# A change to a kernel

A Trainium2 kernel in raw Bass. Each change is traced through the code before it is run; then its result is given, and at the end why.

## The inputs

From the reference program:

~~~python
kernel_name = 'mk_pixart_resid_d1_seqx_r8_8ba66b'
~~~

The reference program's inputs, by name, type and shape:

~~~text
x: float32 [128, 64, 128]
cond_1024: float32 [128, 128]
ctx_1024: float32 [128, 64, 128]
L0_xcond_attn1_wq: float32 [128, 1024]
L0_xcond_attn1_wk: float32 [128, 1024]
L0_xcond_attn1_wv: float32 [128, 1024]
L0_xcond_attn1_wo: float32 [1024, 128]
L0_xcond_attn1_bo: float32 [128]
L0_xcond_attn2_wq: float32 [128, 1024]
L0_xcond_attn2_wk: float32 [128, 1024]
L0_xcond_attn2_wv: float32 [128, 1024]
L0_xcond_attn2_wo: float32 [1024, 128]
L0_xcond_attn2_bo: float32 [128]
L0_xcond_ff_w1: float32 [128, 1024]
L0_xcond_ff_b1: float32 [1024]
L0_xcond_ff_w2: float32 [512, 128]
L0_xcond_ff_b2: float32 [128]
L0_xcond_norm1_w: float32 [128, 256]
L0_xcond_norm1_b: float32 [256]
L0_xcond_norm2_w: float32 [128, 256]
L0_xcond_norm2_b: float32 [256]
L0_xcond_norm3_w: float32 [128, 256]
L0_xcond_norm3_b: float32 [256]
L0_ffn_wqkv: float32 [24, 128]
L0_ffn_w1: float32 [8, 704, 128]
L0_ffn_w2: float32 [8, 128, 352]
~~~

## The kernel

This version passes the check below. Parts that the changes do not touch are left out, as marked.

~~~python
from contextlib import ExitStack
from itertools import count
import concourse.bass as bass
from concourse import mybir
F32 = mybir.dt.float32
F32R = mybir.dt.float32r
U32 = mybir.dt.uint32
ALU = mybir.AluOpType
ACT = mybir.ActivationFunctionType
AX_X = mybir.AxisListType.X
P = 128
EPS = 1e-5
def pixart_block_moe(nc, t_in, out):
    x_d, cond_d, ctx_d = t_in["x"], t_in["cond_1024"], t_in["ctx_1024"]
    B, S, D = x_d.shape
    assert D == P and ctx_d.shape[1] == S == 64
    INNER = t_in["L0_xcond_attn1_wq"].shape[1]
    DH = 64
    H = INNER // DH
    HG = 8
    HH = HG // 2
    DFF = t_in["L0_xcond_ff_w2"].shape[0]
    FT = DFF // P
    E, F2, _ = t_in["L0_ffn_w1"].shape
    F = F2 // 2
    CT = 512
    NT = CT // P
    NC = B * S // CT
# ... lines 29 to 49 left out
    WS = 2 * F + 3 * P
# ... lines 51 to 54 left out
    with ctx:
        def sem(name):
            return ctx.enter_context(nc.semaphore(name))
        def sb(name, shape, dt=F32, where=ctx):
            return where.enter_context(nc.sbuf_tensor(name, shape, dt))
        ident = sb("ident", [P, P])
# ... lines 61 to 99 left out
        hr = tb_hr[:, 0:CT]
        tb3 = sb("tb3", [1, 4, TMX])
        n1 = CT * (GROUPS[0][1] - GROUPS[0][0]) // P
        tb1 = tb_hr[0:1, 0:E * n1].rearrange("p (e n) -> p e n", e=E)
# ... lines 104 to 116 stand in the diff
            b_o = sa("b_o", [P, 2, D])
            b_1 = sa("b_1", [P, 2 * FT])
            b_2 = sa("b_2", [P, 1])
            with ExitStack() as working:
# ... lines 121 to 138 stand in the diff
                st = sw("st", [P, NT, 6])
                lv = [sw(f"lv{k}", [P, 8 if k else 12, NT]) for k in range(4)]
                rt_o = sw("rt_o", [P, NT, E])
                mx = sw("mx", [P, 2, HG])
                sm = sw("sm", [P, NT, HG])
# ... lines 144 to 157 stand in the diff
                condT = sg("condT", [P, B])
                emb = sg("emb", [B, 3, 2 * D])
                ones = sg("ones", [1, P])
        with ExitStack() as phase_b:
# ... lines 162 to 168 stand in the diff
            wt = sbb("wt", [P, 2, 2 * F])
            wd = sbb("wd", [P, 2, 3 * P])
            ux = sbb("ux", [P, 2, 3 * P])
            yo = sbb("yo", [P, TB, D])
            tg = sbb("tg", [P, TB], U32)
# ... lines 174 to 180 stand in the diff
        ld_m, ld_n = sem("ld_m"), sem("ld_n")
        ld_b = sem("ld_b")
        su_pe, su_act, su_dve = sem("su_pe"), sem("su_act"), sem("su_dve")
        emb_w = sem("emb_w")
        ld_x, ld_c, ld_xa, ld_xn, ld_y1 = sem("ld_x"), sem("ld_c"), sem("ld_xa"), sem("ld_xn"), sem("ld_y1")
# ... lines 186 to 193 stand in the diff
        backf = sem("backf")
        y1_done, y2_done, u_done, x1_done = sem("y1_done"), sem("y2_done"), sem("u_done"), sem("x1_done")
# ... lines 196 to 203 left out
        ff_done, gel, glu, glu_hi, glu_lo = sem("ff_done"), sem("gel"), sem("glu"), sem("glu_hi"), sem("glu_lo")
# ... lines 205 to 228 left out
        def mm3(ps, w, m, first=True, last=True, add=False):
            for n, (i, j) in enumerate([(1, 0), (0, 1), (0, 0)]):
                mm = nc.tensor.matmul(ps, w(i), m(j), start=(first and n == 0), stop=(last and n == 2))
            return mm
        def f32(ap):
            return ap.bitcast(F32)
        FK = [(k, min(P, F - k * P)) for k in range(3)]
        assert sum(w for k, w in FK) == F
        WEf = WE[:].rearrange("p e f -> p (e f)")
        SR = [psum[i] for i in range(4)]
# ... lines 239 to 249 stand in the diff
            return SR[n % 4] if n < N1 else [psum[i] for i in (0, 1, 2, 4)][(n - N1) % 4]
        t_of = {t: n for n, t in enumerate(tiles)}
# ... lines 252 to 254 left out
        places = [(NC + 1, 0, HG)] * 2 + [(i, u, h) for i in (NC + 1, NC + 2) for u in range(4) for h in range(HG + 1) if (i, u) != (NC + 1, 0)]
# ... lines 256 to 276 left out
        def ok(c):
            return not isinstance(c, int) or 0 <= c < NC
        def first(c):
            return isinstance(c, int) and c == 0
        def c_last(c):
            return isinstance(c, int) and c == NC - 1
        def live(i, u):
            return ok(i) if u < 2 else ok(i - 1)
        def before(i, u):
            return (i, u - 1) if u else (i - 1, 3)
        def after(i, u):
            return (i, u + 1) if u < 3 else (i + 1, 0)
        def seq(i, u):
            if first(i):
                return u
            if isinstance(i, int) and i == NC:
                return 4 * NC - 4 + u
            return 4 * i - 2 + u
# ... lines 295 to 299 left out
            for i in range(NC - 1, NC + 3):
                body(i)
# ... lines 302 to 321 stand in the diff
                  ((None, 3, "place", pl_out),))
        def place_at(c):
            return (1, 2) if isinstance(c, int) and c > NC - 3 else (4, 5)
        def misc_free(i, u):
            return [(done, i - lag + 1) for _, lag, _, done in STAGES[u] if ok(i - lag)]
# ... lines 327 to 338 left out
        def _(sp):
            sp.dma_start(rawc[:], cond_d).then_inc(ld_n, 16)
            def load_norm(n, done):
                sp.dma_start(rawn[:, n, :], t_in[f"L0_xcond_norm{n + 1}_w"]).then_inc(done, 16)
                sp.dma_start(brow[:, n, :], t_in[f"L0_xcond_norm{n + 1}_b"].unsqueeze(0)).then_inc(done, 16)
            def store_emb(lo, hi):
                last = t_of[("E", hi - 1)]
                sp.wait_ge(su_act, last + 1)
                sp.wait_ge(su_dve, last + 1)
                sp.dma_start(emb_s[:, lo * 2 * D:hi * 2 * D], emb[:, lo:hi, :].rearrange("p n k -> p (n k)")).then_inc(emb_w, 16)
            load_norm(0, ld_n)
            sp.dma_start(x_in[:], x_v[0]).then_inc(ld_x, 16)
# ... lines 351 to 357 stand in the diff
            load_attention(0)
            for n in (1, 2):
# ... lines 360 to 364 left out
            sp.dma_start(raw1[:], t_in["L0_xcond_ff_w1"]).then_inc(ld_m, 16)
            sp.dma_start(raw2[:], t_in["L0_xcond_ff_w2"].rearrange("(t p) n -> p t n", p=P)).then_inc(ld_m, 16)
            sp.dma_start(rawr[:], t_in["L0_ffn_wqkv"]).then_inc(ld_m, 16)
            for a in range(2):
                sp.dma_start(b_o[:, a, :], t_in[f"L0_xcond_attn{a + 1}_bo"].partition_broadcast(P)).then_inc(ld_b, 16)
            sp.dma_start(b_1[:], t_in["L0_xcond_ff_b1"].rearrange("(t p) -> p t", p=P), allow_slow_non_contiguous=True).then_inc(ld_b, 16)
            sp.dma_start(b_2[:], t_in["L0_xcond_ff_b2"].unsqueeze(1)).then_inc(ld_b, 16)
# ... lines 372 to 381 left out
            def load_experts(lo, hi):
                for e in range(lo, hi):
# ... lines 384 to 386 left out
                    sp.dma_start(raw_1[:, r, 0:5, :], t_in["L0_ffn_w1"][e, 0:5 * P, :].rearrange("(j p) n -> p j n", p=P)).then_inc(ld_e[r], 16)
                    sp.dma_start(raw_1[0:2 * F - 5 * P, r, 5, :], t_in["L0_ffn_w1"][e, 5 * P:2 * F, :]).then_inc(ld_e[r], 16)
                    sp.dma_start(raw_2[:, r, :], t_in["L0_ffn_w2"][e]).then_inc(ld_e[r], 16)
# ... lines 390 to 544 left out
        def _(pe):
            pe.wait_ge(consts, 3)
            pe.wait_ge(identity, 2)
            def setup(lo, hi):
                for n, tile in enumerate(tiles):
                    if lo <= n < hi:
                        setup_tile(n, tile)
            def setup_tile(n, tile):
                ps = setup_bank(n)
                if n >= 4:
                    pe.wait_ge(su_dve, n - 3)
                if tile[0] == "T":
                    _, a, k, g = tile
# ... lines 558 to 572 stand in the diff
                elif tile[0] == "C":
                    pe.wait_ge(ld_n, 48)
                    mm = nc.tensor.transpose(ps[:, 0:B], rawc[:], ident[:])
                else:
                    pe.wait_ge(su_dve, t_of[("C",)] + 1)
# ... lines 578 to 580 left out
                    mm = nc.tensor.matmul(ps[:, 0:2 * D], ones[:], brow[:, tile[1], :], start=False, stop=True)
                mm.then_inc(su_pe, 1)
            def wait(w):
                pe.wait_ge(*w)
            def keys(i, u, h, bank):
                a, g = divmod(u, 2)
                if a == 0:
                    pe.wait_ge(hx_lo[0], i + 1)
                else:
# ... lines 590 to 638 stand in the diff
                    mm = nc.tensor.transpose(bank[:, k * P:(k + 1) * P], src(k), ident[:])
                mm.then_inc(done, 1)
# ... lines 641 to 646 left out
            def glu_up(c, f):
# ... lines 648 to 651 left out
                elif c_last(c):
                    pe.wait_ge(glu, n - 1)
                elif not (isinstance(n, int) and n < 1):
                    pe.wait_ge(glu, n)
                for bank, col in zip(glu_banks(c, f), (f * P, DFF + f * P)):
                    mm = mm3(bank[:], lambda k: W1[:, k, col:col + P], lambda k: h3[:, k, :])
                mm.then_inc(ff_done, 1)
            def glu_down(c, f):
                pe.wait_ge(glu_lo, FT * c + f + 1)
                mm3(psF[:], lambda k: W2[:, k, f, :], lambda k: glu_buffers(c, f)[1][:, k, :], first=f == 0, last=f == FT - 1).then_inc(f2_done, 1)
            def router(c):
                for t in range(NT):
                    mm = nc.tensor.matmul(psM[:, t * 3 * E:(t + 1) * 3 * E], hr[:, t * P:(t + 1) * P], WR[:], start=True, stop=True)
                mm.then_inc(rm_done, 1)
            def place(c):
                bank = psM
# ... lines 668 to 675 left out
                nc.tensor.matmul(bank[:, 0:NT * E], allone[:], mc[:].rearrange("p t e -> p (t e)"), start=False, stop=True).then_inc(pl_done, 1)
# ... lines 677 to 681 left out
            def expert_turn(e):
                r = e % RAWS
                if e == 0:
                    pe.wait_ge(sub_done, 4 * seq(NC - 1, 3) + 4)
                    pe.wait_ge(glu, FT * (NC - 2))
                pe.wait_ge(ld_e[r], 48 * (e // RAWS + 1))
                bank = expert_bank(e, 0)
                for j in range(4):
                    mm = nc.tensor.transpose(bank[:, j * P:(j + 1) * P], raw_1[:, r, j, :], ident[:])
                mm.then_inc(eu_pe, 1)
                bank = expert_bank(e, 1)
                nc.tensor.transpose(bank[:, 0:P], raw_1[:, r, 4, :], ident[:])
                nc.tensor.transpose(bank[:, P:P + 64], raw_1[0:64, r, 5, :], ident[0:64, 0:64])
                mm = nc.tensor.transpose(bank[:, P + 64:2 * P + 64], raw_2[:, r, 0:P], ident[:])
                mm.then_inc(eu_pe, 1)
                bank = expert_bank(e, 2)
                nc.tensor.transpose(bank[:, 0:P], raw_2[:, r, P:2 * P], ident[:])
                mm = nc.tensor.transpose(bank[0:F - 2 * P, P:2 * P], raw_2[:, r, 2 * P:F], ident[:])
                mm.then_inc(eu_pe, 1)
            bA, bG, bX, bY = (psum[3], psum[0]), (psum[4], psum[1]), psum[5], psum[7]
            def turn_x(n, r, nth):
# ... lines 703 to 705 left out
                nc.tensor.transpose(bX[:, 0:P], xr[:, r, 0:D], ident[:]).then_inc(xt_pe, 1)
            def up(n, r):
                b = r % 2
                used = None if isinstance(n, int) and n < 2 else n - 2
                if isinstance(n, int) and n - GLU_TILE in (0, 1):
                    pe.wait_ge(glu, FT * NC - 1 + n - GLU_TILE)
# ... lines 712 to 720 left out
            def half_up(bank, r, at):
                for k, w in FK:
                    mm = nc.tensor.matmul(bank[0:w, k * P:(k + 1) * P], wt[:, r % 2, at + k * P:at + k * P + w], xT[:, r % 2, :], start=True, stop=True)
                mm.then_inc(up_pe, 1)
            def down(n, r):
# ... lines 726 to 729 left out
                for k, w in FK:
                    mm = nc.tensor.matmul(bY[:, 0:D], ux[0:w, r % 2, k * P:(k + 1) * P], wd[0:w, r % 2, k * P:(k + 1) * P],
                                          start=k == 0, stop=k == 2)
                mm.then_inc(y_pe, 1)
# ... lines 734 to 750 left out
            def slot(i, u):
                here, last, then = live(i, u), live(*before(i, u)), live(*after(i, u))
# ... lines 753 to 772 stand in the diff
                    bank = banks[j % len(banks)]
# ... lines 774 to 783 stand in the diff
                        pe.wait_ge(f2_out, i - 2)
                    if kind == "v":
                        values(i, u, x, bank)
# ... lines 787 to 794 stand in the diff
                            wait(w)
                        stage(i - lag)
# ... lines 797 to 806 left out
                for h in range(HG):
# ... lines 808 to 822 left out
                    if u == 2 and h == 3 and ok(i - 2) and not c_last(i - 2):
                        if here:
                            pe.wait_ge(sub_done, 4 * seq(i, u) + 4)
# ... lines 826 to 834 left out
                    if glu_here and h in (1, 3, 5):
                        if here and h == 1:
                            pe.wait_ge(sub_done, 4 * seq(i, u) + 4)
# ... lines 838 to 840 left out
                    if u == 3 and ok(i - 3) and h == place_at(i - 3)[0]:
                        for w in misc_free(li, lu):
                            wait(w)
                        place(i - 3)
                    fill(i, u, h)
                    if at_glu(i, u, h):
# ... lines 847 to 865 stand in the diff
            tiles_pe(START[2] - 1, last=True)
        @block.scalar
        def _(act):
            def copy(o, i):
                return nc.scalar.activation(o, i, ACT.Copy)
            def setup(lo, hi):
                for n, tile in enumerate(tiles):
                    if lo <= n < hi:
                        setup_copy(n, tile)
            def setup_copy(n, tile):
                ps = setup_bank(n)
                act.wait_ge(su_pe, n + 1)
                if tile[0] == "T":
                    _, a, k, g = tile
                    op = copy(wT[a][k][:, 4 * g:4 * g + 2, :].rearrange("p a b -> p (a b)"), ps[:, 0:2 * P])
# ... lines 881 to 889 stand in the diff
                    op = copy(condT[:, 0:B // 2], ps[:, 0:B // 2])
                else:
                    op = copy(emb[:, tile[1], D:2 * D], ps[:, D:2 * D])
                op.then_inc(su_act, 1)
# ... lines 894 to 906 stand in the diff
            def ln_hi(c, k):
                act.wait_ge(hx[k], c + 1)
                if k != 2:
                    copy(hr if k == 3 else hf[k][:], ln_bank(c, k)[:]).then_inc(hx_hi[k], 1)
                if k in (0, 2):
                    copy((hk if k == 0 else h3)[:, 0, :], ln_bank(c, k)[:]).then_inc(hx_hi[k], 1)
            def glu_act(c, f):
# ... lines 914 to 922 left out
                nc.scalar.activation(glu_buffers(c, f)[0], glu_banks(c, f)[1][:], ACT.Gelu, bias=b_1[:, FT + f:FT + f + 1]).then_inc(gel, 1)
            def glu_split(c, f):
                n = FT * c + f
                act.wait_ge(glu, n + 1)
                if not (isinstance(n, int) and n < 1):
                    act.wait_ge(f2_done, n - 1 if c_last(c) and f else n)
                gate, halves = glu_buffers(c, f)
                copy(halves[:, 0, :], gate).then_inc(glu_hi, 1)
# ... lines 931 to 936 left out
            def out_glu(c):
                act.wait_ge(f2_done, FT * c + FT)
                if not first(c):
                    act.wait_ge(rt_done, c)
                nc.scalar.activation(oT[:], psF[:], ACT.Identity, bias=b_2[:, 0:1]).then_inc(f2_out, 1)
            def mix_out(c):
                act.wait_ge(rm_done, c + 1)
                copy(oT[:, 0:NT * 3 * E], psM[:, 0:NT * 3 * E]).then_inc(mix_cp, 1)
# ... lines 945 to 947 left out
            def rows_copy(c):
                act.wait_ge(nrm[3], c + 1)
                copy(rows[:, 1, :, 0:D], rows[:, 0, :, 0:D]).then_inc(rw_cp, 1)
# ... lines 951 to 953 left out
            def expert_copy(e):
                if e == 0:
                    act.wait_ge(st_xn, 16 * NC)
                for k, (lo, hi) in enumerate(((0, 4 * P), (4 * P, 2 * F + P), (2 * F + P, WS))):
                    act.wait_ge(eu_pe, 3 * e + k + 1)
                    copy(WE[:, e, lo:hi], psS[(3 * e + k) % 2][:, 0:hi - lo]).then_inc(eu_act, 1)
            def context(c):
                act.wait_ge(cx, c + 1)
                copy(cT[:, 0, :], psM[:]).then_inc(cx_hi, 1)
            bA, bX, bY = (psum[3], psum[0]), psum[5], psum[7]
            def copy_x(n, r):
# ... lines 965 to 967 left out
                copy(xT[:, r % 2, :], bX[:, 0:P]).then_inc(xt_cp, 1)
# ... lines 969 to 973 left out
            def copy_a(n, r):
                if not (isinstance(n, int) and n < 2):
                    act.wait_ge(up_pe, 2 * n - 3)
                copy(wt[:, r % 2, 0:F], WEf[:, bass.ds(place_of(r), F)]).then_inc(wa_cp, 1)
# ... lines 978 to 996 left out
            def fill(i, u, h):
                for n in tiles_at(i, u, h):
                    if n == 0:
                        act.wait_ge(tb_done, 1)
                        act.wait_ge(eu_act, 3 * E)
                        act.wait_ge(o_done[1], NC)
# ... lines 1003 to 1006 left out
            def tiles_act(d, last=False):
                for r in range(TB):
                    step_act(TB * d + r, r, d if r >= 1 else d - 1, last and r == TB - 1)
            def slot(i, u):
# ... lines 1011 to 1025 stand in the diff
                             (0, 3, router_exp), (8, -1, lambda c: ln_hi(c, 0))),
                         3: ((3, 3, gate_exp),)}[u]
                for h in range(HG + 1):
# ... lines 1029 to 1038 left out
                    if h < HG and then:
                        keys_hi(*after(i, u), h, bank_of(i, u, "k", h))
# ... lines 1041 to 1052 stand in the diff
            act.wait_ge(ld_b, 64)
            rounds(act, lambda i: [slot(i, u) for u in range(4)])
# ... lines 1055 to 1062 left out
        def _(dve):
# ... lines 1064 to 1067 left out
            def setup(lo, hi):
                for n, tile in enumerate(tiles):
                    if lo <= n < hi:
                        setup_rest(n, tile)
            def setup_rest(n, tile):
                ps = setup_bank(n)
                dve.wait_ge(su_act, n + 1)
# ... lines 1075 to 1084 stand in the diff
                    op = tensor(lo, ps[:].rearrange("p (a b) -> p a b", a=4), f32(hi), ALU.subtract)
                elif tile[0] == "R":
                    op = nc.vector.tensor_copy(WR[:, 2 * E:], ps[:, 2 * E:3 * E])
                elif tile[0] == "C":
                    op = nc.vector.tensor_copy(condT[:, B // 2:], ps[:, B // 2:B])
                else:
                    op = nc.vector.tensor_scalar(emb[:, tile[1], 0:D], ps[:, 0:D], 1.0, None, ALU.add)
                op.then_inc(su_dve, 1)
            def heads(ap):
                return ap.rearrange("p (h k) -> p h k", h=HG)
# ... lines 1095 to 1113 stand in the diff
                    nc.vector.bn_stats(s[:, t, :], src[:, t, :]).then_inc(stat[k], 1)
                dve.wait_ge(stat[k], z + 4)
                me, M2e, mo, M2o = s[:, :, 1], s[:, :, 2], s[:, :, 4], s[:, :, 5]
                tensor(v[:, 0, :], me, mo, ALU.add).then_inc(stat[k], 1)
                tensor(v[:, 1, :], me, mo, ALU.subtract).then_inc(stat[k], 1)
# ... lines 1119 to 1141 left out
            def ln1_mod(c):
# ... lines 1143 to 1150 left out
                tensor(h1[:], h1[:], mod[:, :, D:2 * D], ALU.add).then_inc(mods[0], 1)
            def ln_lo(c, k):
                dve.wait_ge(hx_hi[k], 2 * c + 2 if k == 0 else c + 1)
                dst = hk if k == 0 else h3
                tensor(dst[:, 1, :], ln_bank(c, k)[:], f32(dst[:, 0, :]), ALU.subtract).then_inc(hx_lo[k], 1)
            tiles3 = lambda ap: ap.rearrange("p (t d) -> p t d", t=NT)
            def after_attn1(c):
                dve.wait_ge(o_done[0], c + 1)
                dve.wait_ge(bias_done[0], c + 1)
                tensor(y1r[:], tiles3(psO[:]), y1r[:], ALU.add).then_inc(y1_done, 1)
# ... lines 1161 to 1167 left out
            def after_attn2(c):
                dve.wait_ge(o_done[1], c + 1)
                dve.wait_ge(bias_done[1], c + 1)
                tensor(y2r[:], tiles3(psO[:]), y2r[:], ALU.add).then_inc(y2_done, 1)
# ... lines 1172 to 1248 left out
            def place_out(c):
                bank = psM
# ... lines 1251 to 1353 left out
            def fill(i, u, h):
                for n in tiles_at(i, u, h):
                    if n == 0:
                        dve.wait_ge(tb_done, 1)
                        dve.wait_ge(eu_act, 3 * E)
                        dve.wait_ge(o_done[1], NC)
# ... lines 1360 to 1363 left out
            def no_pause():
                pass
# ... lines 1366 to 1371 stand in the diff
                    if here:
                        peak(i, u, p)
                    if u == 1 and p == 0 and ok(i - 3):
                        norm4(i - 3)
                    if p >= 4 - EARLY and here:
# ... lines 1377 to 1383 left out
                hooks = {0: ((1, 2, after_attn2), (5, 1, context), (7, 3, after_glu)),
                         1: ((4, 2, stats3), (6, 2, norm3), (8, -1, ln1_stats)),
                         2: ((1, 0, after_attn1), (2, 3, router_sum), (4, 3, router_dot), (3, 2, lambda c: ln_lo(c, 2)), (4, -1, ln1), (6, 2, lambda c: c_last(c) or glu_mul(c, 0)), (7, 2, lambda c: c_last(c) or glu_split_lo(c, 0)), (8, -1, lambda c: ln_lo(c, 0)), (8, 3, top_first)),
                         3: ((0, 3, top_second), (1, 3, counts), (4, 0, stats2), (place_at(i - 3)[1], 3, place_out), (6, 3, gates), (7, 0, norm2))}[u]
                if isinstance(i, int) and (i, u) == (NC, 0):
                    table_a(0, no_pause)
                    table_b(0, no_pause)
                    table_c(0, no_pause)
# ... lines 1392 to 1401 stand in the diff
                    if u == 3 and ok(i - 2) and not c_last(i - 2) and h in (3, 5, 7):
                        glu_mul(i - 2, h // 2)
                    if u == 3 and ok(i - 2) and not c_last(i - 2) and h in (4, 6, 8):
# ... lines 1405 to 1407 left out
                            stage(i - lag)
                    fill(i, u, h)
# ... lines 1410 to 1421 stand in the diff
            tensor(W2[:, 1], raw2[:], f32(W2[:, 0]), ALU.subtract).then_inc(su_dve, 1)
            rounds(dve, lambda i: [slot(i, u) for u in range(4)])
# ... lines 1424 to 1455 left out
        def _(pool):
            nc.gpsimd.memset(ident[:], 0.0).then_inc(identity, 1)
            pool.wait_ge(identity, 1)
            nc.gpsimd.affine_select(out=ident[:], in_=ident[:], compare_op=ALU.not_equal, fill=1.0, base=0,
                                    pattern=[[-1, P]], channel_multiplier=1).then_inc(identity, 1)
# ... lines 1461 to 1465 left out
            nc.gpsimd.memset(chunk_ids[:], CT).then_inc(made, 1)
# ... lines 1467 to 1471 left out
            def number(dst, pattern, start, by):
                n = [count for _, count in pattern]
                size = int(n[0] * (n[1] if len(n) > 1 else 1))
                src = iot[:, 0:size] if len(n) == 1 else iot[:, 0:size].rearrange("p (a b) -> p a b", a=n[0])
                nc.gpsimd.iota(src, pattern=pattern, base=start, channel_multiplier=by).then_inc(made, 1)
                made_n[0] += 1
                pool.wait_ge(made, made_n[0])
                nc.gpsimd.tensor_copy(dst, src).then_inc(made, 1)
# ... lines 1480 to 1492 left out
            def prob(i, u, p):
                pool.wait_ge(rec_done, 4 * seq(i, u) + p + 1)
                v = pr[:, p, :].rearrange("p (h k) -> p h k", h=HG)
                tensor(v, v, sm[:, p, :].unsqueeze(2).broadcast_to([P, HG, 64]), ALU.mult).then_inc(prob_done, 1)
# ... lines 1497 to 1521 left out
            def add_bias(c, a):
# ... lines 1523 to 1526 left out
                tensor(row[:], row[:], b_o[:, a, :].unsqueeze(1).broadcast_to([P, NT, D]), ALU.add).then_inc(bias_done[a], 1)
# ... lines 1528 to 1532 left out
            def router_sub(c):
                pool.wait_ge(rt_peak, c + 1)
                tensor(qk4, qk4, pairs(rt_max, 3), ALU.subtract).then_inc(rt_sub, 1)
# ... lines 1536 to 1589 left out
            def slot(i, u):
                here = live(i, u)
# ... lines 1592 to 1597 left out
                for h in range(HG + 1):
                    if h < NT and here:
                        prob(i, u, h)
                    for at, lag, stage in hooks:
                        if at == h and ok(i - lag):
# ... lines 1603 to 1608 stand in the diff
            ln1_rstd(0)
            rounds(pool, lambda i: [slot(i, u) for u in range(4)])
# ... lines 1611 to 1629 left out
def kernel(**inputs):
# ... lines 1631 to 1635 left out
    arrays, t_in = {}, {}
    for name in _INS:
        a = _np.ascontiguousarray(inputs[name])
        arrays[f"in_{name}_dram"] = a
        t_in[name] = nc.dram_tensor(f"in_{name}_dram", a.shape, _mybir.dt.from_np(a.dtype), kind="ExternalInput").ap()
# ... lines 1641 to 1644 left out
~~~

## The check

Each version is built for the chip and then run in the instruction-level simulator with its race detector on. The run must end, and the outputs must be finite and agree with the reference within bounds. A version can fail by a data race, a semaphore race, a deadlock, NaN or inf, wrong values, a read of memory that it has not written, or a refusal by the build. The simulator fills memory that was never written with NaN and refuses most reads of bytes that still belong to an earlier tile. The race detector takes semaphore waits and drains, with what follows from them, as order. Queue order serves between TensorE's matmuls and transposes, except in the row-tile case below; on another engine it does not order a compute instruction's write after an earlier compute instruction's read, whatever the distance. It also counts as data races, when nothing orders them, two engines on one PSUM bank and 32-partition quadrant, reads included; two matmuls from different row tiles of one tiling mode into one bank and quadrant; and two Pool instructions in which different Q7 cores both read or both write the same 16 partitions, the cores being counted from each operand's start partition. A wait on an engine's compute instruction covers its earlier compute instructions. Most reads of SBUF or PSUM bytes last written under another tensor's name are refused, padding included.

## Change 1, to the kernel above

~~~diff
--- before.py
+++ after.py
@@ -104,13 +104,13 @@
         with ExitStack() as phase_a:
             def sa(name, shape, dt=F32):
                 return sb(name, shape, dt, phase_a)
-            M0, V0 = sa("M0", [P, 2, H, D], F32R), sa("V0", [P, 2, H, D], F32R)
+            M0, WV0, WO0 = sa("M0", [P, 2, H, D], F32R), sa("WV0", [P, 2, INNER], F32R), sa("WO0", [P, H // 2, D])
             hk = sa("hk", [P, 2, CT], F32R)
             hf0 = sa("hf0", [P, CT])
             x_in = sa("x_in", [P, NT, D])
             h1 = sa("h1", [P, NT, D])
-            M1, V1 = sa("M1", [P, 2, H, D], F32R), sa("V1", [P, 2, H, D], F32R)
-            Mw, Vw = [M0, M1], [V0, V1]
+            M1, WV1, WO1 = sa("M1", [P, 2, H, D], F32R), sa("WV1", [P, 2, INNER], F32R), sa("WO1", [P, H // 2, D])
+            Mw, WV, WO = [M0, M1], [WV0, WV1], [WO0, WO1]
             W1 = sa("W1", [P, 2, 2 * DFF], F32R)
             W2 = sa("W2", [P, 2, FT, D], F32R)
             WR = sa("WR", [P, 3 * E])
@@ -121,18 +121,19 @@
                 def sw(name, shape, dt=F32):
                     return sb(name, shape, dt, working)
                 kp = sw("kp", [P, HG, CT])
-                vp = sw("vp", [P, 2 * NT, CT])
+                vp = sw("vp", [P, NT, CT])
+                os = sw("os", [P, HH, CT])
                 pr = sw("pr", [P, NT, CT])
                 pt = sw("pt", [P, NT, CT])
                 hf = [hf0, sw("hf1", [P, CT])]
                 cT = sw("cT", [P, 2, CT], F32R)
                 c_in = sw("c_in", [P, NT, D])
-                mod = sw("mod", [P, NT, 2 * D])
                 h3 = sw("h3", [P, 2, CT], F32R)
                 tmp = sw("tmp", [P, NT, D])
                 res = sw("res", [P, NT, D])
                 y1r = sw("y1r", [P, NT, D])
                 y2r = sw("y2r", [P, NT, D])
+                mod = sw("mod", [P, NT, 2 * D])
                 gl = sw("gl", [P, 2, CT], F32R)
                 oT = sw("oT", [P, CT])
                 htm = sw("htm", [P, NT, D])
@@ -144,14 +145,15 @@
             with ExitStack() as staging:
                 def sg(name, shape, dt=F32):
                     return sb(name, shape, dt, staging)
-                raw, rawo = [], []
-                for a in range(2):
-                    raw.append([sg(f"raw{a}{k}", [P, INNER]) for k in range(3)])
-                    rawo.append(sg(f"rawo{a}", [P, H // 2, D]))
+                raw, wT = [[], []], [[], []]
+                raw[0] += [sg("raw00", [P, INNER]), sg("raw01", [P, INNER])]
+                wT[0] += [sg("wT00", [P, H // 2, P]), sg("wT01", [P, H // 2, P])]
+                raw[0].append(sg("raw02", [P, INNER]))
+                raw[1] += [sg(f"raw1{k}", [P, INNER]) for k in range(3)]
+                wT[1] += [sg(f"wT1{k}", [P, H // 2, P]) for k in range(2)]
                 raw1 = sg("raw1", [P, 2 * DFF])
                 raw2 = sg("raw2", [P, FT, D])
                 rawr = sg("rawr", [3 * E, D])
-                wT = [[sg(f"wT{a}{k}", [P, H // 2, P]) for k in range(3)] for a in range(2)]
                 rawn = sg("rawn", [P, 3, 2 * D])
                 brow = sg("brow", [1, 3, 2 * D])
                 rawc = sg("rawc", [B, D])
@@ -162,7 +164,7 @@
             def sbb(name, shape, dt=F32):
                 return sb(name, shape, dt, phase_b)
             WE = sbb("WE", [P, E, WS])
-            skip = sbb("skip", [P, 8 * H * D + 3 * CT + 2 * NT * D - E * WS + 4 * DFF + 2 * FT * D + 2 * D + 64 + 32])
+            skip = sbb("skip", [P, 5 * H * D + 4 * INNER + 3 * CT + 2 * NT * D - E * WS + 4 * DFF + 2 * FT * D + 2 * D + 64 + 32])
             xr = sbb("xr", [P, TB, RW])
             xT = sbb("xT", [P, 2, P])
             sl = sbb("sl", [P, 2, 3 * P])
@@ -174,7 +176,8 @@
             cb = [[sbb(f"cb{q}{k}", [P, NT * D]) for k in range(3)] for q in range(4)]
         psum = [ctx.enter_context(nc.psum_tensor(f"ps{i}", [P, CT], F32)) for i in range(8)]
         psS, psM, psT, psF, psO = psum[0:2], psum[2], psum[3:6], psum[6], psum[7]
-        RINGS = ([psS[0], *psT, psF, psS[1]], [psS[0], *psT, psF, psS[1]], [psF, *psT], [psT[2], psT[0], psT[1]])
+        TURNED, WEIGHED, SCORED = [*psT, psS[0]], [*psT, psS[1]], [psS[0], *psT]
+        RINGS = ([*psT, *psS, psF], [*psT, *psS, psF], [*psT, psF], [*psT])
         FIRST_KEYS = [psum[5], psum[6], psum[3]]
         consts, identity = sem("consts"), sem("identity")
         ld_w = [sem(f"ld_w{a}") for a in range(2)]
@@ -186,8 +189,10 @@
         ld_mod = [sem(f"ld_mod{n}") for n in range(3)]
         s_done, max_done, sub_done, exp_done = sem("s_done"), sem("max_done"), sem("sub_done"), sem("exp_done")
         sum_done, rec_done, prob_done = sem("sum_done"), sem("rec_done"), sem("prob_done")
-        T_done, pt_done = sem("T_done"), sem("pt_done")
-        v_done, vp_even, vp_odd = sem("v_done"), sem("vp_even"), sem("vp_odd")
+        T_done, pt_act, pt_dve = sem("T_done"), sem("pt_act"), sem("pt_dve")
+        wv_hi, wv_lo = sem("wv_hi"), sem("wv_lo")
+        v_done, vp_done = sem("v_done"), sem("vp_done")
+        w_done, os_done = sem("w_done"), sem("os_done")
         k_done, kp_done = sem("k_done"), sem("kp_done")
         o_done = [sem(f"o_done{a}") for a in range(2)]
         bias_done = [sem(f"bias_done{a}") for a in range(2)]
@@ -239,11 +244,10 @@
         tiles = [("C",), ("E", 0)]
         NE = len(tiles)
         def attention_tiles(a):
-            return ([("T", a, k, g) for k in range(3) for g in range(H // 8)]
-                    + [("M", a, g) for g in range(H // 4)] + [("V", a, g) for g in range(H // 4)])
+            return ([("T", a, k, g) for k in range(2) for g in range(H // 8)]
+                    + [("M", a, g) for g in range(H // 4)])
         tiles += attention_tiles(0)
         N1 = len(tiles)
-        NV = N1 - H // 4
         tiles += attention_tiles(1) + [("E", 1), ("E", 2), ("R",)]
         NSU = len(tiles)
         def setup_bank(n):
@@ -302,20 +306,21 @@
         def k_count(i, u, h):
             return HG * seq(i, u) + h + 1
         EARLY = 2
-        def v_count(i, u, s):
-            return 2 * NT * seq(i, u) + s + 1
+        def v_count(i, u, t):
+            return NT * seq(i, u) + t + 1
         def products(i, u):
-            return ([("v", s) for s in range(2 * NT)] if live(i, u) else []) + ([("k", h) for h in range(HG)] if live(*after(i, u)) else [])
+            return ([("v", t) for t in range(NT)] if live(i, u) else []) + ([("k", h) for h in range(HG)] if live(*after(i, u)) else [])
         def bank_of(i, u, kind, x):
             return RINGS[u][products(i, u).index((kind, x)) % len(RINGS[u])]
         def emptied(i, u, kind, x):
-            return [(vp_even, v_count(i, u, x)), (vp_odd, v_count(i, u, x))] if kind == "v" else [(kp_done, k_count(*after(i, u), x))]
+            return [(vp_done, v_count(i, u, x))] if kind == "v" else [(kp_done, k_count(*after(i, u), x))]
         def left_in(i, u, bank):
             made = [at for at in products(i, u) if bank_of(i, u, *at) is bank]
             return emptied(i, u, *made[-1]) if made else []
-        def half_of(s):
-            t, e = divmod(s, 2)
-            return t, slice(64 * e, 64 * e + 64)
+        def turned(i, u, p):
+            return (pt_dve if p % 2 else pt_act), 2 * seq(i, u) + p // 2 + 1
+        def weighed(i, u, j):
+            return os_done, HH * seq(i, u) + j + 1
         STAGES = (((2, 1, "ln2", hx_hi[1]), (4, 1, "context", cx_lo), (6, 3, "backf", x1_done)),
                   ((4, 3, "ln4", hx_hi[3]), (7, 3, "router", mix_cp)),
                   ((2, 2, "ln3", hx_lo[2]), (6, -1, "ln1", hx_lo[0])),
@@ -351,7 +356,7 @@
             def load_attention(a):
                 for k, n in enumerate(("wq", "wk", "wv")):
                     sp.dma_start(raw[a][k][:], t_in[f"L0_xcond_attn{a + 1}_{n}"]).then_inc(ld_w[a], 16)
-                sp.dma_start(rawo[a][:], t_in[f"L0_xcond_attn{a + 1}_wo"].rearrange("(t p) n -> p t n", p=P)).then_inc(ld_w[a], 16)
+                sp.dma_start(WO[a][:], t_in[f"L0_xcond_attn{a + 1}_wo"].rearrange("(t p) n -> p t n", p=P)).then_inc(ld_w[a], 16)
             def load_mod(c, n):
                 for s in range(2):
                     sp.dma_start(mod[64 * s:64 * s + 64], emb_v[c, n, s].partition_broadcast(64)).then_inc(ld_mod[n], 16)
@@ -558,15 +563,13 @@
                     pe.wait_ge(ld_w[a], 64)
                     for i in range(4):
                         mm = nc.tensor.transpose(ps[:, i * P:(i + 1) * P], raw[a][k][:, (4 * g + i) * P:(4 * g + i + 1) * P], ident[:])
-                elif tile[0] in "MV":
-                    kind, a, g = tile
-                    pe.wait_ge(su_dve, t_of[("T", a, 2, 1)] + 1)
+                elif tile[0] == "M":
+                    _, a, g = tile
+                    pe.wait_ge(su_dve, t_of[("T", a, 1, 1)] + 1)
                     for i in range(4):
                         h = 8 * (g // 2) + 2 * i + g % 2
                         lo = 64 * (h % 2)
-                        w = wT[a][1 if kind == "M" else 2][lo:lo + 64, h // 2, :]
-                        m = wT[a][0][lo:lo + 64, h // 2, :] if kind == "M" else rawo[a][lo:lo + 64, h // 2, :]
-                        mm = nc.tensor.matmul(ps[:, i * P:(i + 1) * P], w, m, start=True, stop=True)
+                        mm = nc.tensor.matmul(ps[:, i * P:(i + 1) * P], wT[a][1][lo:lo + 64, h // 2, :], wT[a][0][lo:lo + 64, h // 2, :], start=True, stop=True)
                 elif tile[0] == "R":
                     pe.wait_ge(ld_m, 112)
                     mm = nc.tensor.transpose(ps[:, 0:3 * E], rawr[:], ident[0:3 * E, 0:3 * E])
@@ -590,49 +593,64 @@
                     pe.wait_ge(cx_lo, i)
                 src = hk if a == 0 else cT
                 mm3(bank[:], lambda k: Mw[a][:, k, g * HG + h, :], lambda k: src[:, k, :]).then_inc(k_done, 1)
-            def values(i, u, s, bank):
+            def values(i, u, t, bank):
                 a, g = divmod(u, 2)
-                t, e = divmod(s, 2)
-                heads = slice(HG * g + HH * e, HG * g + HH * e + HH)
                 src = hk if a == 0 else cT
-                mm3(bank[:], lambda k: src[:, k, t * P:(t + 1) * P],
-                    lambda k: Vw[a][:, k, heads, :].rearrange("p h d -> p (h d)")).then_inc(v_done, 1)
+                mm3(bank[:], lambda k: src[:, k, t * P:(t + 1) * P], lambda k: WV[a][:, k, g * CT:(g + 1) * CT]).then_inc(v_done, 1)
+            def turn(i, u, p):
+                for w in left_in(i, u, TURNED[p]):
+                    wait(w)
+                pe.wait_ge(prob_done, 4 * seq(i, u) + p + 1)
+                for k in range(4):
+                    mm = nc.tensor.transpose(TURNED[p][:, k * P:(k + 1) * P], pr[:, p, k * P:(k + 1) * P], ident[:])
+                mm.then_inc(T_done, 1)
+            def weigh(i, u, pair):
+                j0, j1 = 2 * pair, 2 * pair + 1
+                if pair == 0:
+                    pe.wait_ge(vp_done, v_count(i, u, NT - 1))
+                    wait(turned(i, u, 0))
+                    wait(turned(i, u, 1))
+                else:
+                    for w in left_in(i, u, WEIGHED[3]):
+                        wait(w)
+                for t in range(NT):
+                    if pair == 0 and t > 1:
+                        wait(turned(i, u, t))
+                    if pair == 0 and t > 0 or t == 0:
+                        pe.wait_ge(identity, 2)
+                    for flip in range(2):
+                        for odd in range(2):
+                            for e, j in ((flip, j0), (1 - flip, j1)):
+                                keep = slice(64 * e, 64 * e + 64)
+                                h = 2 * j + odd
+                                g, c = divmod(h, HH)
+                                mm = nc.tensor.matmul(WEIGHED[j][64 * odd:64 * odd + 64, t * P + 64 * e:t * P + 64 * e + 64], vp[keep, t, 64 * h:64 * h + 64],
+                                                      pt[keep, t, c * P + 64 * g:c * P + 64 * g + 64], start=True, stop=True)
+                mm.then_inc(w_done, 1)
             def scores(i, u, p):
-                n = 4 * seq(i, u) + p
                 if p == 0:
                     pe.wait_ge(kp_done, k_count(i, u, HG - 1))
                     if u == 2:
                         pe.wait_ge(hx_hi[1], i)
-                if not (isinstance(n, int) and n < 2):
-                    pe.wait_ge(sub_done, n - 1)
+                elif live(*before(i, u)):
+                    wait(weighed(*before(i, u), p - 1))
+                bank = SCORED[p][:].rearrange("p (c s k) -> p c s k", c=HH, s=2)
                 for s in range(2):
                     cols = slice(p * P + 64 * s, p * P + 64 * s + 64)
-                    mm = nc.tensor.matmul(psS[p % 2][64 * s:64 * s + 64, :].rearrange("p (h k) -> p h k", h=HG),
-                                          hf[u // 2][:, cols], kp[:, :, cols], start=True, stop=True)
+                    for g in range(2):
+                        mm = nc.tensor.matmul(bank[64 * g:64 * g + 64, :, s, :], hf[u // 2][:, cols], kp[:, HH * g:HH * g + HH, cols], start=True, stop=True)
                 mm.then_inc(s_done, 1)
-            def turn(i, u, p):
-                n = 4 * seq(i, u) + p
-                for w in left_in(i, u, psT[p]) if p < 3 else [(pt_done, n - 2)]:
-                    wait(w)
-                pe.wait_ge(prob_done, n + 1)
-                for k in range(4):
-                    mm = nc.tensor.transpose(psT[p % 3][:, k * P:(k + 1) * P], pr[:, p, k * P:(k + 1) * P], ident[:])
-                mm.then_inc(T_done, 1)
-            def weigh(i, u, p):
-                n = 4 * seq(i, u) + p
+            def project(i, u, j):
                 a, g = divmod(u, 2)
-                if p == 0 and u == 0 and ok(i - 2):
+                if j == 0 and u == 0 and ok(i - 2):
                     pe.wait_ge(y2_done, i - 1)
-                if p == 0 and u == 2:
+                if j == 0 and u == 2:
                     pe.wait_ge(y1_done, i + 1 if ok(i) else NC)
-                pe.wait_ge(pt_done, n + 1)
-                pe.wait_ge(vp_even, v_count(i, u, 2 * p + 1))
-                pe.wait_ge(vp_odd, v_count(i, u, 2 * p + 1))
-                for m in range(4):
-                    for s in range(2):
-                        mm = nc.tensor.matmul(psO[64 * s:64 * s + 64, p * D:(p + 1) * D], pt[:, p, m * P + 64 * s:m * P + 64 * s + 64],
-                                              vp[:, 2 * p + s, m * D:(m + 1) * D], start=(g == 0 and p == 0 and m == 0), stop=(g == 1 and p == NT - 1 and m == 3))
-                if g == 1 and p == NT - 1:
+                wait(weighed(i, u, j))
+                for t in range(NT):
+                    mm = nc.tensor.matmul(psO[:, t * D:(t + 1) * D], os[:, j, t * P:(t + 1) * P], WO[a][:, HH * g + j, :],
+                                          start=(g == 0 and j == 0 and t == 0), stop=(g == 1 and j == HH - 1 and t == NT - 1))
+                if g == 1 and j == HH - 1:
                     mm.then_inc(o_done[a], 1)
             def turn4(bank, done, src):
                 for k in range(4):
@@ -753,20 +771,22 @@
                 li, lu = before(i, u)
                 if last:
                     for p in range(NT):
+                        if p == NT - 1 and u == 3 and ok(i - 2) and not c_last(i - 2):
+                            pe.wait_ge(glu, FT * (i - 2) + 1)
+                        if p == NT - 1 and u == 0 and ok(i - 3):
+                            pe.wait_ge(glu, FT * (i - 2))
                         turn(li, lu, p)
                 if u == 0 and ok(i - 3) and not c_last(i - 3):
                     glu_down(i - 3, FT - 1)
+                if last:
+                    for pair in range(2):
+                        weigh(li, lu, pair)
                 if here:
-                    if u == 3 and ok(i - 2):
-                        pe.wait_ge(glu, FT * (i - 2) + 1)
-                    if u == 0 and ok(i - 3):
-                        pe.wait_ge(glu, FT * (i - 2))
-                    scores(i, u, 0)
-                for p in range(NT):
-                    if here and p < NT - 1:
-                        scores(i, u, p + 1)
-                    if last:
-                        weigh(li, lu, p)
+                    for p in range(NT):
+                        scores(i, u, p)
+                if last:
+                    for j in range(HH):
+                        project(li, lu, j)
                 def product(kind, x):
                     made, banks = products(i, u), RINGS[u]
                     j = made.index((kind, x))
@@ -774,10 +794,8 @@
                     if j >= len(banks):
                         for w in emptied(i, u, *made[j - len(banks)]):
                             wait(w)
-                    elif bank in psT and last:
-                        pe.wait_ge(pt_done, 4 * seq(li, lu) + (4, 2, 3)[psT.index(bank)])
-                    elif bank in psS and here:
-                        pe.wait_ge(sub_done, 4 * seq(i, u) + 3 + psS.index(bank))
+                    elif bank in SCORED and here:
+                        pe.wait_ge(sub_done, 4 * seq(i, u) + SCORED.index(bank) + 1)
                     elif bank in psS and isinstance(i, int) and i == NC:
                         pe.wait_ge(eu_act, 3 * E)
                     elif bank is psF and u < 2 and ok(i - 3):
@@ -787,8 +805,8 @@
                     else:
                         keys(*after(i, u), x, bank)
                 if here:
-                    for s in range(2 * NT):
-                        product("v", s)
+                    for t in range(NT):
+                        product("v", t)
                 def misc(lag, stage, evacuated=None):
                     if ok(i - lag):
                         for w in misc_free(i, u)[:evacuated] if evacuated else misc_free(li, lu):
@@ -847,19 +865,17 @@
                         for f in range(FT - 2, FT):
                             glu_down(NC - 1, f)
                 fill(i, u, HG)
-            setup(0, NV)
+            setup(0, N1)
             pe.wait_ge(mods[0], 2)
             turn4(ln_bank(0, 0), hx[0], lambda t: h1[:, t, :])
-            setup(NV, N1)
-            pe.wait_ge(su_dve, NV)
+            pe.wait_ge(su_dve, N1)
             for h in range(HG):
-                if h == 2:
-                    pe.wait_ge(su_dve, N1)
                 if h >= len(FIRST_KEYS):
                     pe.wait_ge(kp_done, h + 1 - len(FIRST_KEYS))
                 keys(0, 0, h, FIRST_KEYS[h % len(FIRST_KEYS)])
             setup(N1, NSU)
             pe.wait_ge(su_dve, NSU)
+            pe.wait_ge(wv_lo, 2)
             rounds(pe, lambda i: [slot(i, u) for u in range(4)])
             with pe.Fori(EARLY_TILES // TB, START[2] - 1) as d:
                 tiles_pe(d)
@@ -881,9 +897,6 @@
                 elif tile[0] == "M":
                     _, a, g = tile
                     op = copy(Mw[a][:, 0, 8 * (g // 2) + g % 2:8 * (g // 2) + 8:2, :], ps[:].rearrange("p (a b) -> p a b", a=4))
-                elif tile[0] == "V":
-                    _, a, g = tile
-                    op = copy(Vw[a][:, 0, HH * g:HH * g + HH, :], ps[:].rearrange("p (a b) -> p a b", a=HH))
                 elif tile[0] == "R":
                     op = copy(WR[:, 0:2 * E], ps[:, 0:2 * E])
                 elif tile[0] == "C":
@@ -894,13 +907,15 @@
             def exp(i, u, p):
                 act.wait_ge(sub_done, 4 * seq(i, u) + p + 1)
                 nc.scalar.activation(pr[:, p, :], pr[:, p, :], ACT.Exp, scale=SCALE).then_inc(exp_done, 1)
-            def turn_hi(i, u, p):
+            def turn_out(i, u, p):
                 act.wait_ge(T_done, 4 * seq(i, u) + p + 1)
-                copy(pt[:, p, :], psT[p % 3][:]).then_inc(pt_done, 1)
-            def values_hi(i, u, s):
-                t, rows_to = half_of(s)
-                act.wait_ge(v_done, v_count(i, u, s))
-                copy(vp[rows_to, 2 * t, :], bank_of(i, u, "v", s)[0:64, :]).then_inc(vp_even, 1)
+                copy(pt[:, p, :], TURNED[p][:]).then_inc(pt_act, 1)
+            def weighed_out(i, u, j):
+                act.wait_ge(w_done, 2 * seq(i, u) + j // 2 + 1)
+                copy(os[:, j, :], WEIGHED[j][:]).then_inc(os_done, 1)
+            def values_out(i, u, t):
+                act.wait_ge(v_done, v_count(i, u, t))
+                copy(vp[:, t, :], bank_of(i, u, "v", t)[:]).then_inc(vp_done, 1)
             def keys_hi(i, u, h, bank):
                 act.wait_ge(k_done, k_count(i, u, h))
                 copy(kp[:, h, :], bank[:]).then_inc(kp_done, 1)
@@ -1011,15 +1026,18 @@
                 here, last, then = live(i, u), live(*before(i, u)), live(*after(i, u))
                 li, lu = before(i, u)
                 if last:
-                    for p in range(NT):
-                        turn_hi(li, lu, p)
+                    for p in (0, 2):
+                        turn_out(li, lu, p)
                 if u == 0 and ok(i - 3):
                     out_glu(i - 3)
+                if last:
+                    for j in range(HH):
+                        weighed_out(li, lu, j)
                 if here:
                     for p in range(NT):
                         exp(i, u, p)
-                    for s in range(2 * NT):
-                        values_hi(i, u, s)
+                    for t in range(NT):
+                        values_out(i, u, t)
                 hooks = {0: ((3, 1, lambda c: ln_hi(c, 1)), (5, 1, context)),
                          1: ((5, 3, lambda c: ln_hi(c, 3)), (6, 3, rows_copy), (8, 3, mix_out)),
                          2: ((3, 2, lambda c: ln_hi(c, 2)), (5, 2, lambda c: c_last(c) or glu_act(c, 0)), (6, 2, lambda c: c_last(c) or glu_split(c, 0)),
@@ -1041,12 +1059,16 @@
                     if isinstance(i, int) and (i, u) == (NC, 0) and h < HG:
                         expert_copy(h)
                     fill(i, u, h)
-            setup(0, NV)
+            def split_values(a):
+                act.wait_ge(ld_w[a], 64)
+                copy(WV[a][:, 0, :], raw[a][2][:]).then_inc(wv_hi, 1)
+            setup(0, N1)
             ln_hi(0, 0)
-            setup(NV, N1)
+            split_values(0)
             for h in range(HG):
                 keys_hi(0, 0, h, FIRST_KEYS[h % len(FIRST_KEYS)])
             setup(N1, NSU)
+            split_values(1)
             act.wait_ge(ld_m, 112)
             copy(W1[:, 0, :], raw1[:]).then_inc(su_act, 1)
             copy(W2[:, 0], raw2[:]).then_inc(su_act, 1)
@@ -1075,10 +1097,6 @@
                 if tile[0] == "T":
                     _, a, k, g = tile
                     op = nc.vector.tensor_copy(wT[a][k][:, 4 * g + 2:4 * g + 4, :].rearrange("p a b -> p (a b)"), ps[:, 2 * P:])
-                elif tile[0] == "V":
-                    _, a, g = tile
-                    hi, lo = (Vw[a][:, k, HH * g:HH * g + HH, :] for k in range(2))
-                    op = tensor(lo, ps[:].rearrange("p (a b) -> p a b", a=HH), f32(hi), ALU.subtract)
                 elif tile[0] == "M":
                     _, a, g = tile
                     hi, lo = (Mw[a][:, k, 8 * (g // 2) + g % 2:8 * (g // 2) + 8:2, :] for k in range(2))
@@ -1095,19 +1113,18 @@
             def peak(i, u, p):
                 n = 4 * seq(i, u) + p
                 dve.wait_ge(s_done, n + 1)
-                nc.vector.tensor_reduce(mx[:, p % 2, :], heads(psS[p % 2][:]), AX_X, ALU.max).then_inc(max_done, 1)
+                nc.vector.tensor_reduce(mx[:, p % 2, :], heads(SCORED[p][:]), AX_X, ALU.max).then_inc(max_done, 1)
                 dve.wait_ge(max_done, n + 1)
-                tensor(heads(pr[:, p, :]), heads(psS[p % 2][:]), mx[:, p % 2, :].unsqueeze(2).broadcast_to([P, HG, 64]), ALU.subtract).then_inc(sub_done, 1)
+                tensor(heads(pr[:, p, :]), heads(SCORED[p][:]), mx[:, p % 2, :].unsqueeze(2).broadcast_to([P, HG, 64]), ALU.subtract).then_inc(sub_done, 1)
             def total(i, u, p):
                 n = 4 * seq(i, u) + p
                 dve.wait_ge(exp_done, n + 1)
                 nc.vector.tensor_reduce(sm[:, p, :], heads(pr[:, p, :]), AX_X, ALU.add).then_inc(sum_done, 1)
                 dve.wait_ge(sum_done, n + 1)
                 nc.vector.reciprocal(sm[:, p, :], sm[:, p, :]).then_inc(rec_done, 1)
-            def values_odd(i, u, s):
-                t, rows_to = half_of(s)
-                dve.wait_ge(v_done, v_count(i, u, s))
-                nc.vector.tensor_copy(vp[rows_to, 2 * t + 1, :], bank_of(i, u, "v", s)[64:128, :]).then_inc(vp_odd, 1)
+            def turn_out(i, u, p):
+                dve.wait_ge(T_done, 4 * seq(i, u) + p + 1)
+                nc.vector.tensor_copy(pt[:, p, :], TURNED[p][:]).then_inc(pt_dve, 1)
             def ln_stats(k, c, src):
                 z, v, s = 12 * c, lv[k], st
                 for t in range(NT):
@@ -1366,6 +1383,9 @@
             def slot(i, u):
                 here, last, then = live(i, u), live(*before(i, u)), live(*after(i, u))
                 li, lu = before(i, u)
+                if last:
+                    for p in (1, 3):
+                        turn_out(li, lu, p)
                 for p in range(NT):
                     if u == 2 and p == 2 and ok(i - 3):
                         router_peak(i - 3)
@@ -1392,10 +1412,7 @@
                     table_d(0, no_pause)
                 if here:
                     total(i, u, 2)
-                    values_odd(i, u, 0)
                     total(i, u, 3)
-                    for s in range(1, 2 * NT):
-                        values_odd(i, u, s)
                 for h in range(HG + 1):
                     if at_glu(i, u, h):
                         glu_rows(NC - 1)
@@ -1410,12 +1427,16 @@
             setup(0, NE)
             ln1_stats(0)
             ln1_norm(0)
-            setup(NE, NV - H // 4)
+            def split_values(a):
+                dve.wait_ge(wv_hi, a + 1)
+                tensor(WV[a][:, 1, :], raw[a][2][:], f32(WV[a][:, 0, :]), ALU.subtract).then_inc(wv_lo, 1)
+            setup(NE, N1 - H // 4)
             ln1_mod(0)
-            setup(NV - H // 4, NV)
+            setup(N1 - H // 4, N1)
             ln_lo(0, 0)
-            setup(NV, N1)
+            split_values(0)
             setup(N1, NSU)
+            split_values(1)
             dve.wait_ge(su_act, NSU + 1)
             tensor(W1[:, 1, :], raw1[:], f32(W1[:, 0, :]), ALU.subtract).then_inc(su_dve, 1)
             dve.wait_ge(su_act, NSU + 2)
@@ -1603,6 +1624,7 @@
                             stage(i - lag)
                     for n in tiles_at(i, u, h):
                         if n == 0:
+                            pool.wait_ge(o_done[1], NC)
                             tag(0, 0, 0)
                             tag(1, 1, 0)
                         step_pool(n, n % TB, n // TB, (n + 2) // TB)
~~~

### Trace

1. The diff in order.
- V0/V1 become WV0/WV1 and WO0/WO1. `vp` shrinks to NT rows and `os` is added. `mod` moves later in `working`. The staging order changes and `wT` keeps two entries per attention. `skip` is resized.
- TURNED, WEIGHED and SCORED name PSUM banks, and RINGS changes. `pt_done`, `vp_even` and `vp_odd` become `pt_act`, `pt_dve` and `vp_done`. `wv_hi`, `wv_lo`, `w_done` and `os_done` are new.
- The "V" setup tiles and NV go. `v_count` counts NT per slot. `turned` and `weighed` are new helpers.
- SP loads `WO` directly.
- PE gets new `values`, `turn`, `weigh`, `scores` and `project`, a new slot order and a final `wv_lo` wait.
- ACT gets `turn_out` for 0 and 2, `weighed_out`, `values_out` and `split_values`. DVE gets `turn_out` for 1 and 3, SCORED banks in `peak`, and `split_values`. Pool gains a wait on `o_done[1]`.

2. Sizes. The `g` ranges and the reference t_of[("T", a, 1, 1)] fit H = 16, so INNER = 1024. Old phase_a had 4 x 4096 = 16384 floats in M and V. New is 2 x (4096 + 2048 + 1024) = 14336. The `skip` term goes from 8*H*D = 16384 to 5*H*D + 4*INNER = 10240 + 4096 = 14336. Both drop by 2048, so WE and `skip` still cover the same things. `vp` plus `os` is 4 + 4 rows of CT against 8 before. Space does not grow.

3. Does `kp` overwrite staging still in use? `kp` takes floats 0 to 4096 of `working`. Staging places raw00, raw01, wT00 and wT01 exactly there. `pe.wait_ge(su_dve, N1)` precedes the first keys, so every T and M tile of attention 0 is drained. raw02 starts at 4096, under `vp`. The first `vp` write follows `v_done`, which follows `pe.wait_ge(wv_lo, 2)`. Both splits are finished by then, so the overlay is clean.

4. Is `mod` clear of staging? Before it stand 4096 + 2048 + 2048 + 2048 + 2048 + 512 + 1024 + 512 floats, then h3, tmp, res, y1r and y2r, so it starts near 17408. Staging is shorter after losing two wT and two rawo buffers. With DFF around 512 it ends below 15000. `c_in` may now lie over `emb`; its load and waits are in left-out lines, and nothing is concluded from that.

5. WV and WO writers. `copy(WV[a][:, 0, :], raw[a][2][:])` waits `ld_w[a]` 64, which is four DMAs of 16, the WO load among them. DVE subtracts after `wv_hi` a+1. PE waits `wv_lo` 2 before rounds. PE observed `ld_w` in the T tiles, so WO is also ordered before `project`.

6. Score layout. `bank` has columns (c, s, k) and partitions 64g + query. The softmax is over 64 keys for each (c, s). After `turn`, block c of `pt` has rows 64s + k and columns 64g + query. `weigh` takes h = 2j + odd, g = h // 4, c = h % 4. For h = 5: j = 2, odd = 1, g = 1, c = 1, columns 128 + 64. The output at partitions 64*odd holds head h, and `project` multiplies WO rows HH*g + j, the same head pair. The algebra is right.

7. Bank turnover between engines. `turn` p = 3 writes psS[0] and p = 0..2 write psT. In `weigh`, pair 0 writes psT[0] and psT[1] after turned 0 and 1. It waits for turned 2 and 3 at t = 2 and 3, so pair 1 may take psT[2]. psS[1] gets the `left_in` waits. `scores` p = 0 takes psS[0], already drained. p = 1..3 take psT[0..2] behind weighed(p-1). Products wait `sub_done` by SCORED index. In a slot without `here`, `project` has already awaited all four `os_done` values. No cross-engine bank conflict shows.

8. Operand reuse. ACT and DVE write `pt` after T_done of the new slot, and PE's T_done covers the earlier `weigh` reads. `os` is rewritten after the next `w_done`, later than `project` on PE. `vp` is rewritten after `v_done`, later than `weigh`. For `pr`, the DVE subtraction waits `s_done`, issued after the four turns. These close.

9. Counts. Two `weigh` calls give `w_done` 2*seq + 1 and + 2, and ACT waits 2*seq + j // 2 + 1. For seq 0: 1, 1, 2, 2. `os_done` reaches 4 per slot, `pt_act` and `pt_dve` 2 each, matching `turned`. ACT goes turn_out, weighed_out, exp. DVE goes turn_out, peak. PE goes turn, weigh, scores, project. No cycle arises: weighed_out needs only PE's weigh, and scores need only os_done and kp_done.

10. `project` accumulation: psO gets start only at g = 0, j = 0, t = 0. Other column blocks find clear bits and overwrite, then accumulate. The y1_done and y2_done waits stand before it. Sound.

11. Row tiles inside `weigh`. The operands are `vp[keep, t, ...]` and `pt[keep, t, ...]` with keep = 64e..64e+64, so K = 64 and the row tile starts at 0 or 64. The output is WEIGHED[j][64*odd:64*odd+64], M = 64. Pair 0, t = 0, flip 0, odd 0: (e=0, j0) into psT[0] partitions 0-63, then (e=1, j1) into psT[1]. Odd 1 does the same at partitions 64-127. Flip 1, odd 0: (e=1, j0) into psT[0] partitions 0-63. Are the first and the fifth matmul ordered? They are one tiling mode, row tiles 0 and 64, in the same bank and the same two quadrants, at columns 0-63 and 64-127. No wait stands inside the flip loop.

12. Could something supply the order? The fifth follows the second on row tile 64 by queue order, but the second is itself unordered with the first. `pe.wait_ge(identity, 2)` stands only before the flip loop, and is a Pool semaphore long since met, so it orders no PE completion. `mm.then_inc(w_done, 1)` comes only at the end of a pair, and PE never waits on it inside the pair. The Trainium skill's PSUM page says that two TensorE writes from different row tiles of one tiling mode into one bank and quadrant raise the collision error. It quotes the vendor that software must synchronise them. The TensorE page gives in-order completion, but the check names this case as outside queue order. Disjoint columns do not help, since the conflict is by bank and quadrant.

13. Was this present before? The old `weigh` read full 128-row operands: pt[:, p, ...] and vp[:, 2p+s, ...]. The "M" tile has lo = 64 * (h % 2) with h % 2 = g % 2, constant through a tile, so one bank sees one row tile. The mixing of row tiles in one bank is new. It repeats at each t: flip 1 leaves row tile 64 in j0 at odd 0, and the next t starts row tile 0 there.

14. Remaining: Pool's extra `o_done[1]` wait at n = 0 matches those of ACT and DVE. PE produces it without any tile of that fill, so no hang is visible.

15. Forecast: the values and semaphore counts look right and no deadlock shows. The first fault met should be the row-tile conflict in `weigh`, on the first weighed slot and on every schedule. It is a data race in PSUM. The remaining doubt is whether the detector accepts the spacing that the flip order gives.

Verdict before the run: it fails with a data race (chance of passing: 30 in 100).

### Result

The version failed with a data race.

~~~text
PsumBankConflict: PSUM bank conflict (core 0): PE WRITE(ps3) and the earlier PE WRITE(ps3) both use PSUM bank 3, partitions 0-31, and nothing orders them: the earlier instruction is PE instruction #169 and engine PE is only synchronized with PE instructions through #160. PSUM collision: two Tensor Engine matmuls from different row tiles (stationary operands at SBUF partitions 0 and 64, tiling mode 64x64) write the same PSUM bank quadrant (partitions 0-63 and 0-63) without ordering. The PE array runs different row tiles of one tiling mode concurrently; on trn2 this is NRT error 1004 (PSUM_COLLISION) at 4 or more fp32 columns per matmul and silently wrong sums at 1-2 columns.
Prior Instruction I-1823 :  PE Matmult wait:S[identity]>=2 out=[dt.float32@ps3_set:[[512, 64], [1, 64]]] in=[dt.float32@pt_set:[[2048, 64], [1, 64]], dt.float32@vp_set:[[2048, 64], [1, 64]]] start_tensor_calc=True stop_tensor_calc=True tile_size=(64, 64) tile_position=(0, 0) 
Current Instruction I-1827 :  PE Matmult out=[dt.float32@ps3_set+64:[[512, 64], [1, 64]]] in=[dt.float32@pt_set+131072:[[2048, 64], [1, 64]], dt.float32@vp_set+131072:[[2048, 64], [1, 64]]] start_tensor_calc=True stop_tensor_calc=True tile_size=(64, 64) tile_position=(64, 0) 
~~~

## Trying a fix

Steps 11 and 12 found this fault: instructions I-1823 and I-1827 are the first and fifth matmuls, at SBUF partitions 0 and 64, both into ps3, that is `WEIGHED[0]`. A repair can order them or give each row tile its own bank; separate banks need no wait inside the loop.

~~~diff
--- before.py
+++ after.py
@@ -619,11 +619,12 @@
                     if pair == 0 and t > 0 or t == 0:
                         pe.wait_ge(identity, 2)
-                    for flip in range(2):
+                    for j in (j0, j1):
                         for odd in range(2):
-                            for e, j in ((flip, j0), (1 - flip, j1)):
+                            for e in range(2):
                                 keep = slice(64 * e, 64 * e + 64)
                                 h = 2 * j + odd
                                 g, c = divmod(h, HH)
-                                mm = nc.tensor.matmul(WEIGHED[j][64 * odd:64 * odd + 64, t * P + 64 * e:t * P + 64 * e + 64], vp[keep, t, 64 * h:64 * h + 64],
+                                at = 64 * (NT * (j - j0) + t)
+                                mm = nc.tensor.matmul(WEIGHED[j0 + e][64 * odd:64 * odd + 64, at:at + 64], vp[keep, t, 64 * h:64 * h + 64],
                                                       pt[keep, t, c * P + 64 * g:c * P + 64 * g + 64], start=True, stop=True)
                 mm.then_inc(w_done, 1)
@@ -647,5 +648,5 @@
                 if j == 0 and u == 2:
                     pe.wait_ge(y1_done, i + 1 if ok(i) else NC)
-                wait(weighed(i, u, j))
+                wait(weighed(i, u, j | 1))
                 for t in range(NT):
                     mm = nc.tensor.matmul(psO[:, t * D:(t + 1) * D], os[:, j, t * P:(t + 1) * P], WO[a][:, HH * g + j, :],
@@ -913,5 +914,7 @@
             def weighed_out(i, u, j):
                 act.wait_ge(w_done, 2 * seq(i, u) + j // 2 + 1)
-                copy(os[:, j, :], WEIGHED[j][:]).then_inc(os_done, 1)
+                pair, e = divmod(j, 2)
+                rows_of = os[:].rearrange("p j n -> p (j n)")[:, 2 * CT * pair:2 * CT * pair + 2 * CT].rearrange("p (t e k) -> p t e k", e=2, k=64)
+                copy(rows_of[:, :, e, :], WEIGHED[j][:].rearrange("p (t k) -> p t k", k=64)).then_inc(os_done, 1)
             def values_out(i, u, t):
                 act.wait_ge(v_done, v_count(i, u, t))
~~~

Every weighed bank now receives one row tile: `psT[0]` and `psT[2]` rows 0-63, `psT[1]` and `psS[1]` rows 64-127. Eight blocks of 64 columns fill each bank exactly, and the strided copies restore the layout of `os`. `project` waits for both copies of its pair; counts and bank releases stay as they were. The risks are an access pattern refusal and a later fault hidden by the first, for example at the overlay of `c_in` on `emb`. Chance of passing: 74 in 100.

The patched version passed the check.

The pass confirms that one row tile per bank cures the fault, without a new wait between the row tiles. The regrouped writes, the strided copies and the changed wait passed together; none was tested alone, and nothing was run on a chip. `project` at j = 0 and j = 2 now awaits both copies of its pair, because each copy fills half the columns of both rows of `os`. No other printed place shows the slip.

## Why change 1 failed

The deciding rule is in the check and on the Trainium skill's PSUM page: two row tiles of one tiling mode that write one bank and quadrant need ordering, and disjoint columns do not help. That page measured error 1004 at 4 or more fp32 columns; each matmul here writes 64, so the same error can be raised on a chip. Before the change, `weigh` contracted over all 128 rows, so there was only one row tile.

The trace in hindsight. Steps 11 and 12 decided it, and both hold; step 13 rightly showed that the mixing was new. Step 9 overstates one point: scores do not need only `os_done` and `kp_done`, for at `u == 2` they also wait on `hx_hi[1]`, which ACT's `ln_hi(c, 1)` raises two slots earlier, so its conclusion of no cycle is unharmed. Step 4 assumed DFF around 512 and left `c_in` over `emb` open because its waits are not printed; step 14 judged Pool's wait on partly unprinted code. The patched version kept both, and its pass showed no fault there. The result settles step 15's doubt: the flip spacing does not count as order.

To carry over. When matmuls contract over part of the 128 rows, list for each PSUM bank and quadrant which row tiles of one tiling mode write it. Wherever the row tile changes in such a list, even for disjoint columns, require a wait or an explicit drain that covers the earlier matmul, or give each row tile its own bank or quadrant.
